# Later first-trip schedule for splitting the expert weights, with three staging slots and all low-part subtractions on GpSimd

A Trainium2 kernel in raw Bass, reviewed for correctness before it was run.

## The reference

~~~python
import numpy as np
import jax
import jax.numpy as jnp
def _softmax(x, axis=-1):
    return jax.nn.softmax(x, axis=axis)
def _gelu(x):
    return jax.nn.gelu(x, approximate=True)
def _silu(x):
    return jax.nn.silu(x)
def _sigmoid(x):
    return jax.nn.sigmoid(x)
def _layernorm(x, axis=-1, eps=1e-05):
    m = jnp.mean(x, axis=axis, keepdims=True)
    v = jnp.var(x, axis=axis, keepdims=True)
    return (x - m) / jnp.sqrt(v + eps)
def _scatter_add(tgt, idx, src, axis=0):
    return tgt.at[idx].add(src)
def _segment_sum(src, seg, n):
    return jax.ops.segment_sum(src, seg, n)
kernel_name = 'mk_vit_tower_cls_d1_tok_img1024_r4_31c033'
def setup_inputs(seed: int=0):
    np.random.seed(seed)
    _w = jnp.asarray
    def _rec_inputs():
        import jax
        import jax.numpy as jnp
        _rk = jax.random.key(seed)
        x = -0.00016672 + 0.999947 * jax.random.normal(jax.random.fold_in(_rk, 1), (64, 3, 96, 96), jnp.float32)
        cls_tok = 0.02 * jax.random.normal(jax.random.fold_in(_rk, 5), (1, 1, 256), jnp.float32)
        return (x, cls_tok)
    x, cls_tok = _rec_inputs()
    def _L0_tok_setup():
        import jax, jax.numpy as jnp
        import numpy as np
        IMAGE_SIZE = 96
        PATCH = 16
        N_EMBD = 256
        C = 3
        N_PATCHES = (IMAGE_SIZE // PATCH) ** 2
        PATCH_DIM = C * PATCH * PATCH
        key = jax.random.key(seed)
        kx, kw, kb, kp = jax.random.split(key, 4)
        B = 64
        x = jax.random.normal(kx, (B, C, IMAGE_SIZE, IMAGE_SIZE), dtype=jnp.float32)
        bound = 1.0 / np.sqrt(PATCH_DIM)
        W = jax.random.uniform(kw, (N_EMBD, PATCH_DIM), minval=-bound, maxval=bound, dtype=jnp.float32)
        b = jax.random.uniform(kb, (N_EMBD,), minval=-bound, maxval=bound, dtype=jnp.float32)
        pos_embd = jax.random.normal(kp, (1, N_PATCHES, N_EMBD), dtype=jnp.float32) * 0.02
        return {'x': x, 'W': W, 'b': b, 'pos_embd': pos_embd}
    _L0_tok_all = _L0_tok_setup()
    _L0_tok_in = {k: v for k, v in _L0_tok_all.items() if k in ('W', 'b', 'pos_embd')}
    del _L0_tok_all
    def _L0_attn_setup():
        import jax, jax.numpy as jnp
        import numpy as np
        EMB = 256
        HEADS = 16
        ATT = EMB // HEADS
        key = jax.random.key(seed)
        ks = jax.random.split(key, 5)
        s = 1.0 / np.sqrt(EMB)
        return {'x': jax.random.normal(ks[0], (4, 512, EMB), dtype=jnp.float32), 'Wq': jax.random.uniform(ks[1], (EMB, HEADS * ATT), jnp.float32, -s, s), 'Wk': jax.random.uniform(ks[2], (EMB, HEADS * ATT), jnp.float32, -s, s), 'Wv': jax.random.uniform(ks[3], (EMB, HEADS * ATT), jnp.float32, -s, s), 'Wo': jax.random.uniform(ks[4], (HEADS * ATT, EMB), jnp.float32, -s, s)}
    _L0_attn_all = _L0_attn_setup()
    _L0_attn_in = {k: v for k, v in _L0_attn_all.items() if k in ('Wq', 'Wk', 'Wv', 'Wo')}
    del _L0_attn_all
    def _L0_ffn_setup():
        import jax, jax.numpy as jnp
        import numpy as np
        DIM = 256
        INTER = 128
        E = 16
        TOPK = 4
        N_GROUPS = 4
        TOPK_GROUPS = 2
        ROUTE_SCALE = 1.0
        INIT_STD = 0.02
        B, S = (2, 256)
        key = jax.random.key(seed)
        ks = jax.random.split(key, 8)
        return {'x': jax.random.normal(ks[0], (B, S, DIM), jnp.float32), 'gate_w': jax.random.normal(ks[1], (E, DIM), jnp.float32) * INIT_STD, 'gate_bias': jnp.zeros((E,), jnp.float32), 'w1': jax.random.normal(ks[2], (E, INTER, DIM), jnp.float32) * INIT_STD, 'w2': jax.random.normal(ks[3], (E, DIM, INTER), jnp.float32) * INIT_STD, 'w3': jax.random.normal(ks[4], (E, INTER, DIM), jnp.float32) * INIT_STD, 'ws1': jax.random.normal(ks[5], (INTER, DIM), jnp.float32) * INIT_STD, 'ws2': jax.random.normal(ks[6], (DIM, INTER), jnp.float32) * INIT_STD, 'ws3': jax.random.normal(ks[7], (INTER, DIM), jnp.float32) * INIT_STD}
    _L0_ffn_all = _L0_ffn_setup()
    _L0_ffn_in = {k: v for k, v in _L0_ffn_all.items() if k in ('gate_w', 'gate_bias', 'w1', 'w2', 'w3', 'ws1', 'ws2', 'ws3')}
    del _L0_ffn_all
    return {'x': x, 'cls_tok': cls_tok, 'L0_tok_W': _L0_tok_in['W'], 'L0_tok_b': _L0_tok_in['b'], 'L0_tok_pos_embd': _L0_tok_in['pos_embd'], 'L0_attn_Wq': _L0_attn_in['Wq'], 'L0_attn_Wk': _L0_attn_in['Wk'], 'L0_attn_Wv': _L0_attn_in['Wv'], 'L0_attn_Wo': _L0_attn_in['Wo'], 'L0_ffn_gate_w': _L0_ffn_in['gate_w'], 'L0_ffn_gate_bias': _L0_ffn_in['gate_bias'], 'L0_ffn_w1': _L0_ffn_in['w1'], 'L0_ffn_w2': _L0_ffn_in['w2'], 'L0_ffn_w3': _L0_ffn_in['w3'], 'L0_ffn_ws1': _L0_ffn_in['ws1'], 'L0_ffn_ws2': _L0_ffn_in['ws2'], 'L0_ffn_ws3': _L0_ffn_in['ws3']}
def reference(x, cls_tok, L0_tok_W, L0_tok_b, L0_tok_pos_embd, L0_attn_Wq, L0_attn_Wk, L0_attn_Wv, L0_attn_Wo, L0_ffn_gate_w, L0_ffn_gate_bias, L0_ffn_w1, L0_ffn_w2, L0_ffn_w3, L0_ffn_ws1, L0_ffn_ws2, L0_ffn_ws3):
    import jax
    import jax.numpy as jnp
    def _L0_tok_ref(x, W, b, pos_embd):
        import jax, jax.numpy as jnp
        import numpy as np
        IMAGE_SIZE = 96
        PATCH = 16
        N_EMBD = 256
        C = 3
        N_PATCHES = (IMAGE_SIZE // PATCH) ** 2
        PATCH_DIM = C * PATCH * PATCH
        B, Cc, H, Wd = x.shape
        p = PATCH
        Hp, Wp = (H // p, Wd // p)
        patches = x.reshape(B, Cc, Hp, p, Wp, p)
        patches = patches.transpose(0, 2, 4, 1, 3, 5)
        patches = patches.reshape(B, Hp * Wp, Cc * p * p)
        out = jnp.einsum('bnd,ed->bne', patches, W) + b + pos_embd
        return out
    def _L0_attn_ref(x, Wq, Wk, Wv, Wo):
        import jax, jax.numpy as jnp
        import numpy as np
        EMB = 256
        HEADS = 16
        ATT = EMB // HEADS
        b, t, _ = x.shape
        h, d = (HEADS, ATT)
        scale = d ** (-0.25)
        q = (x @ Wq).reshape(b, t, h, d) * scale
        k = (x @ Wk).reshape(b, t, h, d) * scale
        v = (x @ Wv).reshape(b, t, h, d)
        dot = jnp.einsum('bqhd,bkhd->bhqk', q, k)
        causal = jnp.tril(jnp.ones((t, t), dtype=bool))
        dot = jnp.where(causal[None, None], dot, -jnp.inf)
        attn = jax.nn.softmax(dot, axis=-1)
        out = jnp.einsum('bhqk,bkhd->bqhd', attn, v).reshape(b, t, h * d)
        return out @ Wo
    def _L0_ffn_ref(x, gate_w, gate_bias, w1, w2, w3, ws1, ws2, ws3):
        import jax, jax.numpy as jnp
        import numpy as np
        DIM = 256
        INTER = 128
        E = 16
        TOPK = 4
        N_GROUPS = 4
        TOPK_GROUPS = 2
        ROUTE_SCALE = 1.0
        INIT_STD = 0.02
        B, S = (2, 256)
        Bx, Sx, D = x.shape
        T = Bx * Sx
        xf = x.reshape(T, D)
        scores = jax.nn.sigmoid(xf @ gate_w.T)
        original_scores = scores
        s = scores + gate_bias
        sg = s.reshape(T, N_GROUPS, E // N_GROUPS)
        group_scores = sg.max(axis=-1)
        _, gidx = jax.lax.top_k(group_scores, TOPK_GROUPS)
        keep = jnp.zeros((T, N_GROUPS), bool).at[jnp.arange(T)[:, None], gidx].set(True)
        s_masked = jnp.where(keep[:, :, None], sg, -jnp.inf).reshape(T, E)
        _, idx = jax.lax.top_k(s_masked, TOPK)
        weights = jnp.take_along_axis(original_scores, idx, axis=1) * ROUTE_SCALE
        comb = jnp.zeros((T, E), x.dtype).at[jnp.arange(T)[:, None], idx].add(weights)
        h1 = jnp.einsum('td,eid->tei', xf, w1)
        h3 = jnp.einsum('td,eid->tei', xf, w3)
        h = jax.nn.silu(h1) * h3
        y = jnp.einsum('tei,edi,te->td', h, w2, comb)
        z = jax.nn.silu(xf @ ws1.T) * (xf @ ws3.T) @ ws2.T
        return (y + z).reshape(Bx, Sx, D)
    h = _L0_tok_ref(x, L0_tok_W, L0_tok_b, L0_tok_pos_embd)
    h = jnp.concatenate([jnp.broadcast_to(cls_tok, (h.shape[0], 1, h.shape[2])), h], axis=1)
    h = h + _L0_attn_ref(_layernorm(h, axis=-1), L0_attn_Wq, L0_attn_Wk, L0_attn_Wv, L0_attn_Wo)
    h = h + _L0_ffn_ref(_layernorm(h, axis=-1), L0_ffn_gate_w, L0_ffn_gate_bias, L0_ffn_w1, L0_ffn_w2, L0_ffn_w3, L0_ffn_ws1, L0_ffn_ws2, L0_ffn_ws3)
    return h
_drawn_inputs = setup_inputs
def setup_inputs(seed=0):
    import zlib
    import numpy as np
    out = dict(_drawn_inputs(seed))
    spreads = {'L0_ffn_gate_bias': (0.0, 1.299)}
    factors = {'L0_ffn_gate_w': 25.277, 'L0_ffn_ws1': 2.84, 'L0_ffn_ws2': 2.797, 'L0_ffn_ws3': 2.787}
    for name, (base, spread) in spreads.items():
        noise = np.random.default_rng([zlib.crc32(name.encode()), seed]).standard_normal(out[name].shape)
        drawn = base * np.exp(spread * noise) if base else spread * noise
        out[name] = jnp.asarray(drawn.astype(out[name].dtype))
    for name, factor in factors.items():
        out[name] = (out[name] * factor).astype(out[name].dtype)
    return out
~~~

## The kernel before

This version passed the check below.

Parts that the change does not touch are left out, as marked.

~~~python
from contextlib import ExitStack
import numpy as np
import concourse.bass as bass
from concourse import mybir
ALU = mybir.AluOpType
ACT = mybir.ActivationFunctionType
AX = mybir.AxisListType
F32 = mybir.dt.float32
F32R = mybir.dt.float32r
BF16 = mybir.dt.bfloat16
P = 128
B, N, D = 64, 37, 256
HEADS, HD = 16, 16
PC = 6
E, TOPK = 16, 4
GROUPS, TOPG = 4, 2
ITERS = 8
IMGS = B // ITERS
TOK = IMGS * N
TILES = -(-TOK // P)
ROWS = [min(P, TOK - P * t) for t in range(TILES)]
PAIRS = IMGS // 2
HG = 8
NE = E + 1
EPS = 1e-5
NEG = -1e30
SPAN = 64 + N
FILL = {"next": 1, "norm1": 1, "v": 1, "att0a": 1, "att0b": 1, "att1a": 1, "att1b": 1, "att2a": 1, "att2b": 1,
        "att3a": 1, "att3b": 1, "att4a": 1, "att4b": 1, "wo": 1, "norm2": 1, "turn2": 1,
        "route0": 1, "route1": 1, "route2": 1}
assert sum(FILL.values()) == NE + 2
SPLIT = {"turn1": (0, 1, 2), "v": (3,), "att0a": (4,), "att0b": (5,), "att1a": (6,), "att1b": (7, 8), "att2a": (9,),
         "att2b": (10, 11), "att3a": (12,), "att3b": (13, 14), "att4a": (15,), "att4b": (16,)}
assert sum(SPLIT.values(), ()) == tuple(range(NE))
def build(nc, xT, wpT, pos, bias, wqkvo, gateT, gbias, wexp, ident, causal, hmask, vmask, below, out, comb_dram):
    with ExitStack() as ctx:
        def sb(name, shape, dt=F32):
            return ctx.enter_context(nc.sbuf_tensor(name, shape, dt))
        wp_s = sb("wp_s", [P, PC, D])
        tab = sb("tab", [P, TILES, D])
        w_s = sb("w_s", [P, 4, 2, D])
        gate_s = sb("gate_s", [P, 2, E])
        gb_s = sb("gb_s", [P, TILES, E])
        wexp_h = sb("wexp_h", [P, NE, 6, P], F32R)
        wexp_l = sb("wexp_l", [P, NE, 6, P], F32R)
        id_s = sb("id_s", [P, P])
        idb_s = sb("idb_s", [P, SPAN], BF16)
        causal_s = sb("causal_s", [P, HG, N], BF16)
        hmask_s = sb("hmask_s", [P, HG])
        vmask_s = sb("vmask_s", [2 * N, 2])
        below_s = sb("below_s", [P, E, E])
        half_s = sb("half_s", [P, 1])
        eps_s = sb("eps_s", [P, 1])
        shared_s = sb("shared_s", [P, 1])
        x_s = sb("x_s", [P, PC, TOK])
        h_nat = sb("h_nat", [P, TILES, D])
        xn = sb("xn", [P, TILES, D])
        h2 = sb("h2", [P, TILES, D])
        hnT = h2[:].rearrange("p t d -> p (t d)")[:, 0:2 * TOK].rearrange("p (c t) -> p c t", c=2)
        turn = sb("turn", [P, 4 * TOK])
        tT = turn[:, 0:2 * TOK].rearrange("p (c t) -> p c t", c=2)
        v_sb = turn[0:2 * N, 0:PAIRS * D].rearrange("p (m d) -> p m d", d=D)
        st = sb("st", [P, 2, TILES, 6])
        mv = sb("mv", [P, 2, TILES, 2])
        ve = sb("ve", [P, 2, TILES])
        rstd = sb("rstd", [P, 2, TILES])
        qT = sb("qT", [P, 2, IMGS, N])
        kT = sb("kT", [P, 2, IMGS, N])
        oT = qT[:].rearrange("p g m t -> p g (m t)")
        work = sb("work", [P, 4 * HG * N + 2 * HEADS * N])
        bdk = work[:, 0:4 * HG * N].rearrange("p (g m n) -> p g m n", g=2, m=2)
        ex = work[:, 4 * HG * N:].rearrange("p (b h k) -> p b h k", b=2, h=HEADS)
        ecmp = work[:, 0:2 * TILES * E * E].rearrange("p (s t e f) -> p s t e f", s=2, t=TILES, e=E)
        causal_f = work[:, 0:HG * N].rearrange("p (h k) -> p h k", h=HG)
        tmp = sb("tmp", [P, 12 * P])
        th, s1, us, gs = (tmp[:, TOK * n:TOK * n + TOK] for n in range(4))
        bdv = sb("bdv", [2 * N, IMGS, D])
        nmax = sb("nmax", [P, 2, HEADS])
        rsum = sb("rsum", [P, 2, HEADS])
        rinv = sb("rinv", [P, 2, HEADS])
        ptT = sb("ptT", [2 * N, 8, 2, N])
        lg = sb("lg", [P, TILES, E])
        lg1 = sb("lg1", [P, TILES, E])
        sc = sb("sc", [P, TILES, E])
        biased = sb("biased", [P, TILES, E])
        gmax = sb("gmax", [P, TILES, GROUPS])
        gcmp = sb("gcmp", [P, 2, TILES, GROUPS, GROUPS])
        grank = sb("grank", [P, TILES, GROUPS])
        keep = sb("keep", [P, TILES, GROUPS])
        kneg = sb("kneg", [P, TILES, GROUPS])
        sm = sb("sm", [P, TILES, E])
        rank = sb("rank", [P, TILES, E])
        comb = sb("comb", [P, TILES, E])
        combT = sb("combT", [E, TOK])
        x_h = sb("x_h", [P, 2, 2, TOK], F32R)
        x_l = sb("x_l", [P, 2, 2, TOK], F32R)
        h2T = sb("h2T", [P, 2, 2, TOK])
        cb = sb("cb", [P, 2, 2, TOK])
        raw = [a.rearrange("p (c q) -> p c q", c=6) for a in
               (tmp[:, 0:6 * P], tmp[:, 6 * P:12 * P], cb[:].rearrange("p b e t -> p (b e t)")[:, 0:6 * P],
                h2T[:].rearrange("p b c t -> p (b c t)")[:, 0:6 * P])]
        SLOTS = len(raw)
        g_h = sb("g_h", [P, 2, TOK], F32R)
        g_l = sb("g_l", [P, 2, TOK], F32R)
        yo = sb("yo", [P, 2, TOK])
        front = [ctx.enter_context(nc.psum_tensor(f"front{b}", [P, 512], F32)) for b in range(4)]
        ps_h1, ps_h3, ps_y0, ps_y1 = (ctx.enter_context(nc.psum_tensor(n, [P, 512], F32))
                                      for n in ("ps_h1", "ps_h3", "ps_y0", "ps_y1"))
        names = """x_in w_in raw_in0 raw_in1 raw_in2 raw_in3 raw_h raw_l0 raw_l1 tab_sum init
        banks_zero wp_in table_in v_ok v_in patched h_ok h_stat h_agg h_var h_rstd xn_ok xT_ps hnT_ok qk_ps qk_ok v_ps bdv_ok
        bdk0 bdk1 s_ps s_max s_sub s_exp s_sum s_inv s_norm pt_ps pt_ok o_ps o_ok
        wo_ps h2_ok h2_stat h2_agg h2_var h2_rstd x2_ok t2_ps t2_ok xh_ok xl_ok lg_ps lg_exp
        route_step comb_ok ct_ps ct_ok cb_stored cb_in0 cb_in1
        h1_ps h3_ps th_ok s1_ok u_ok y_out g_ok gh_ok gl_ok y_ps yo_ok stored""".split()
        S = {n: ctx.enter_context(nc.semaphore(n)) for n in names}
        block = ctx.enter_context(nc.Block())
        TABLE_LOADS = 3
        CONST_LOADS = 7
        INITS = 6
        ROUTE_STEPS = 18
        PATCH_BANKS = (2, 3, 0)
        def tile(t):
            return slice(P * t, P * t + ROWS[t])
        def parity(buf, i):
            return buf[:, bass.ds(i % 2, 1)].rearrange("p b c t -> p (b c) t")
        def passes(slot):
            before = 0
            for name, n in FILL.items():
                if name == slot:
                    return range(before - 1, before - 1 + n)
                before += n
            return range(0)
        @block.sync
        def _(sp):
            sp.dma_start(wp_s[:], wpT).then_inc(S["wp_in"], 16)
            for dst, src in ((tab[:], pos), (h2[:], bias), (id_s[:], ident)):
                sp.dma_start(dst, src).then_inc(S["table_in"], 16)
            for dst, src in ((w_s[:], wqkvo), (causal_f, causal), (hmask_s[:], hmask), (vmask_s[:], vmask), (gate_s[:], gateT),
                             (gb_s[:], gbias), (below_s[:], below)):
                sp.dma_start(dst, src).then_inc(S["w_in"], 16)
            def load_experts(es):
                for e in es:
                    if e >= SLOTS:
                        sp.wait_ge(S[f"raw_l{e % 2}"], (e - SLOTS) // 2 + 1)
                    sp.dma_start(raw[e % SLOTS], wexp[:, e]).then_inc(S[f"raw_in{e % SLOTS}"], 16)
            def values(i):
                sp.wait_ge(S["v_ok"], (i + 1) * PAIRS)
                for r in range(2):
                    for im in range(2):
                        sp.dma_start(bdv[N * r:N * r + N].rearrange("t (p m) d -> t p m d", m=2)[:, :, im],
                                     v_sb[N * im:N * im + N]).then_inc(S["v_in"], 16)
            def next_images(i):
                sp.wait_ge(S["patched"], (i + 1) * TILES)
                sp.dma_start(x_s[:], xT[bass.ds(i + 1, 1)].rearrange("i p c t -> p (i c) t")) \
                    .then_inc(S["x_in"], 16)
            def weights_rows(i, first):
                sp.wait_ge(S["ct_ok"], i + 1)
                sp.dma_start(comb_dram[bass.ds(i, 1)].rearrange("i e t -> (i e) t"), combT[:]) \
                    .then_inc(S["cb_stored"], 16)
                if not first:
                    sp.wait_ge(S["yo_ok"], i)
                    sp.dma_start(out[:, :, bass.ds((i - 1) * TOK, TOK)], yo[:]).then_inc(S["stored"], 16)
                sp.wait_ge(S["cb_stored"], (i + 1) * 16)
            def spread(i, q, first):
                if q >= 2:
                    sp.wait_ge(S["g_ok"], i * NE + 2 * q - 1)
                elif not first:
                    sp.wait_ge(S["g_ok"], (i - 1) * NE + NE - 2 + 2 * q)
                src = comb_dram[bass.ds(i, 1), 2 * q:2 * q + 2].rearrange("i e t -> i (e t)")
                sp.dma_start(cb[:, q % 2].rearrange("p e t -> p (e t)"), src.to_broadcast([P, 2 * TOK])) \
                    .then_inc(S[f"cb_in{q % 2}"], 16)
            def iteration(i, first, more):
                weights_rows(i, first)
                for q in range(2):
                    spread(i, q, first)
                values(i + 1)
                if more:
                    next_images(i + 1)
                for q in range(2, E // 2):
                    spread(i, q, first)
            sp.sem_inc(S["stored"], 16)
            load_experts(range(SLOTS + 2))
            values(0)
            load_experts(range(SLOTS + 2, NE))
            next_images(0)
            for odd in range(2):
                sp.wait_ge(S[f"raw_l{odd}"], (NE + 1 - odd) // 2)
            iteration(0, True, True)
            with sp.Fori(1, ITERS - 2) as i:
                iteration(i, False, True)
            iteration(ITERS - 2, False, False)
            weights_rows(ITERS - 1, False)
            for q in range(E // 2):
                spread(ITERS - 1, q, False)
            for slot in range(2):
                sp.wait_ge(S[f"cb_in{slot}"], 16 * ITERS * E // 4)
            sp.wait_ge(S["yo_ok"], ITERS)
            sp.dma_start(out[:, :, (ITERS - 1) * TOK:ITERS * TOK], yo[:]).then_inc(S["stored"], 16)
            sp.wait_ge(S["stored"], 16 * (ITERS + 1))
        @block.gpsimd
        def _(pool):
            pool.memset(half_s[:], -0.5).then_inc(S["init"], 1)
            pool.memset(eps_s[:], EPS).then_inc(S["init"], 1)
            pool.memset(shared_s[:], 0.5).then_inc(S["init"], 1)
            pool.wait_ge(S["init"], INITS)
            pool.wait_ge(S["w_in"], 16 * CONST_LOADS)
            def weigh(j, k):
                pool.wait_ge(S["u_ok"], j * NE + k + 1)
                if k >= 1:
                    q = (k - 1) // 2
                    pool.wait_ge(S[f"cb_in{q % 2}"], 16 * (j * (E // 4) + q // 2 + 1))
                if k >= 1:
                    pool.wait_ge(S["gl_ok"], j * NE + k)
                weights = cb[:, (k - 1) // 2 % 2, (k - 1) % 2] if k else shared_s[:].to_broadcast([P, TOK])
                pool.tensor_tensor(gs, us, weights, ALU.mult).then_inc(S["g_ok"], 1)
            def experts(j, slot):
                if j is None:
                    for e in SPLIT.get(slot, ()):
                        if e % 2 == 0:
                            pool.wait_ge(S["raw_h"], e + 1)
                            pool.tensor_tensor(wexp_l[:, e], raw[e % SLOTS], wexp_h[:, e].bitcast(F32),
                                               ALU.subtract).then_inc(S["raw_l0"], 1)
                else:
                    for k in passes(slot):
                        if k + 1 < NE:
                            weigh(j, k + 1)
                    if slot == "route2":
                        pool.wait_ge(S["y_out"], j + 1)
                        pool.tensor_tensor(yo[:], yo[:], parity(h2T, j), ALU.add).then_inc(S["yo_ok"], 1)
            def rstds(i, which, tiles, agg, var, done):
                for t in tiles:
                    r = ROWS[t]
                    pool.wait_ge(S[agg], i * TILES + t + 1)
                    pool.tensor_tensor(ve[0:r, which, t:t + 1], mv[0:r, which, t, 1:2], eps_s[0:r],
                                       ALU.add).then_inc(S[var], 1)
                    pool.wait_ge(S[var], i * TILES + t + 1)
                    pool.tensor_tensor(rstd[0:r, which, t:t + 1], ve[0:r, which, t:t + 1], half_s[0:r],
                                       ALU.pow).then_inc(S[done], 1)
            def iteration(i, j, more):
                for slot in ("norm1", "turn1"):
                    experts(j, slot)
                def heads_apart(p):
                    if p == 0:
                        pool.wait_ge(S["qk_ok"], i * 4 + 4)
                    else:
                        pool.wait_ge(S["s_ps"], i * PAIRS + p)
                    pool.tensor_tensor(
                        bdk[:, 1].rearrange("p m (h k) -> p m h k", h=HG),
                        kT[:, 1, 2 * p:2 * p + 2, None, :].to_broadcast([P, 2, HG, N]),
                        hmask_s[:, None, :, None].to_broadcast([P, 2, HG, N]),
                        ALU.mult).then_inc(S["bdk1"], 1)
                heads_apart(0)
                experts(j, "v")
                for p in range(PAIRS + 1):
                    if p + 1 < PAIRS:
                        heads_apart(p + 1)
                    experts(j, f"att{p}a")
                    if p < PAIRS:
                        pool.wait_ge(S["s_inv"], i * PAIRS + p + 1)
                        pool.tensor_tensor(ex[0:SPAN, p % 2], ex[0:SPAN, p % 2],
                                           rinv[0:SPAN, p % 2, :, None].to_broadcast([SPAN, HEADS, N]),
                                           ALU.mult).then_inc(S["s_norm"], 1)
                    experts(j, f"att{p}b")
                experts(j, "wo")
                rstds(i, 1, range(TILES), "h2_agg", "h2_var", "h2_rstd")
                for slot in ("norm2", "turn2", "route0", "route1"):
                    experts(j, slot)
                if more:
                    rstds(i + 1, 0, range(2), "h_agg", "h_var", "h_rstd")
                experts(j, "route2")
                experts(i, "next")
                if more:
                    rstds(i + 1, 0, range(2, TILES), "h_agg", "h_var", "h_rstd")
            rstds(0, 0, range(TILES), "h_agg", "h_var", "h_rstd")
            iteration(0, None, True)
            with pool.Fori(1, ITERS - 1) as i:
                iteration(i, i - 1, True)
            iteration(ITERS - 1, ITERS - 2, False)
            for slot in list(FILL)[1:]:
                experts(ITERS - 1, slot)
        @block.scalar
        def _(act):
            act.dma_start(x_s[:], xT[0]).then_inc(S["x_in"], 16)
            def experts(j, slot):
                if j is None:
                    for e in SPLIT.get(slot, ()):
                        act.wait_ge(S[f"raw_in{e % SLOTS}"], 16 * (e // SLOTS + 1))
                        act.activation(wexp_h[:, e], raw[e % SLOTS], ACT.Copy).then_inc(S["raw_h"], 1)
                else:
                    for k in passes(slot):
                        if k + 1 < NE:
                            act.wait_ge(S["h1_ps"], j * NE + k + 2)
                            if k >= 0:
                                act.wait_ge(S["s1_ok"], j * NE + k + 1)
                            act.activation(th, ps_h1[:, 0:TOK], ACT.Tanh, scale=0.5).then_inc(S["th_ok"], 1)
                        if 0 <= k < NE:
                            act.wait_ge(S["g_ok"], j * NE + k + 1)
                            if k >= 2:
                                act.wait_ge(S["y_ps"], j * NE + k - 1)
                            act.activation(g_h[:, k % 2], gs, ACT.Copy).then_inc(S["gh_ok"], 1)
                    if slot == "route2":
                        act.wait_ge(S["y_ps"], (j + 1) * NE)
                        act.wait_ge(S["stored"], 16 * (j + 1))
                        act.activation(yo[:, 0], ps_y0[:, 0:TOK], ACT.Copy)
                        act.activation(yo[:, 1], ps_y1[:, 0:TOK], ACT.Copy).then_inc(S["y_out"], 1)
            def iteration(i, j):
                experts(j, "norm1")
                for t in range(TILES):
                    act.wait_ge(S["xT_ps"], i * TILES + t + 1)
                    act.activation(hnT[:, :, tile(t)],
                                   front[2 + t % 2][:, 0:2 * P].rearrange("p (c t) -> p c t", c=2)[:, :, 0:ROWS[t]],
                                   ACT.Copy).then_inc(S["hnT_ok"], 1)
                experts(j, "turn1")
                for n in range(4):
                    g, is_k = divmod(n, 2)
                    act.wait_ge(S["qk_ps"], i * 4 + n + 1)
                    act.activation((kT if is_k else qT)[:, g], front[n][:, 0:TOK].rearrange("p (m t) -> p m t", t=N),
                                   ACT.Copy, scale=1.0 if is_k else HD ** -0.5).then_inc(S["qk_ok"], 1)
                for p in range(PAIRS):
                    act.wait_ge(S["v_ps"], i * PAIRS + p + 1)
                    act.activation(v_sb[:, p], front[p][0:2 * N, 0:D], ACT.Copy).then_inc(S["v_ok"], 1)
                experts(j, "v")
                for p in range(PAIRS + 1):
                    experts(j, f"att{p}a")
                    if p < PAIRS:
                        act.wait_ge(S["s_sub"], i * PAIRS + p + 1)
                        act.activation(ex[0:SPAN, p % 2], ex[0:SPAN, p % 2], ACT.Exp).then_inc(S["s_exp"], 1)
                    if p >= 1:
                        q = p - 1
                        for hf in range(2):
                            act.wait_ge(S["pt_ps"], (i * PAIRS + q) * 2 + hf + 1)
                            act.activation(
                                ptT[:, 4 * hf:4 * hf + 4],
                                front[2 + hf][0:2 * N, :].rearrange("p (c m t) -> p c m t", c=4, m=2)[:, :, :, 0:N],
                                ACT.Copy).then_inc(S["pt_ok"], 1)
                    if p < PAIRS:
                        act.wait_ge(S["v_in"], (i + 1) * 64)
                        for odd in range(2):
                            vals = bdv[:, 2 * p:2 * p + 2].rearrange("t m (g o d) -> t (m g) o d", o=2, d=HD)[:, :, odd]
                            act.activation(vals, vals, ACT.Copy, scale=vmask_s[:, odd:odd + 1]).then_inc(S["bdv_ok"], 1)
                    experts(j, f"att{p}b")
                experts(j, "wo")
                experts(j, "norm2")
                if j is None:
                    act.wait_ge(S["raw_l1"], NE // 2)
                for t in range(TILES):
                    act.wait_ge(S["t2_ps"], i * TILES + t + 1)
                    turned = front[2 + t % 2][:].rearrange("p (c t) -> p c t", c=4)[:, :, 0:ROWS[t]]
                    act.activation(tT[:, :, tile(t)], turned[:, 2:4], ACT.Copy).then_inc(S["t2_ok"], 1)
                    act.activation(parity(h2T, i)[:, :, tile(t)], turned[:, 0:2], ACT.Copy).then_inc(S["t2_ok"], 1)
                act.wait_ge(S["w_in"], 16 * CONST_LOADS)
                act.wait_ge(S["t2_ok"], (i + 1) * TILES * 2)
                act.activation(parity(x_h, i), tT, ACT.Copy).then_inc(S["xh_ok"], 1)
                experts(j, "turn2")
                act.wait_ge(S["lg_ps"], i + 1)
                act.activation(lg[:], front[0][:, 0:TILES * E].rearrange("p (t e) -> p t e", e=E), ACT.Exp,
                               scale=-1.0).then_inc(S["lg_exp"], 1)
                for slot in ("route0", "route1", "route2"):
                    experts(j, slot)
                experts(i, "next")
                act.wait_ge(S["ct_ps"], i + 1)
                act.activation(combT[:], front[1][0:E, 0:TOK], ACT.Copy).then_inc(S["ct_ok"], 1)
            iteration(0, None)
            with act.Fori(1, ITERS) as i:
                iteration(i, i - 1)
            for slot in list(FILL)[1:]:
                experts(ITERS - 1, slot)
        @block.vector
        def _(dve):
            for b in front:
                dve.memset(b[:], 0.0).then_inc(S["banks_zero"], 1)
            dve.memset(xn[:], 0.0).then_inc(S["init"], 1)
            dve.wait_ge(S["table_in"], 16 * TABLE_LOADS)
            dve.tensor_tensor(tab[:], tab[:], h2[:], ALU.add).then_inc(S["tab_sum"], 1)
            dve.wait_ge(S["w_in"], 16 * CONST_LOADS)
            dve.tensor_copy(idb_s[:], id_s[:, 0:SPAN]).then_inc(S["init"], 1)
            dve.tensor_copy(causal_s[:], causal_f).then_inc(S["init"], 1)
            dve.wait_ge(S["tab_sum"], 1)
            def experts(j, slot):
                if j is None:
                    for e in SPLIT.get(slot, ()):
                        if e % 2 == 1:
                            dve.wait_ge(S["raw_h"], e + 1)
                            dve.tensor_tensor(wexp_l[:, e], raw[e % SLOTS], wexp_h[:, e].bitcast(F32),
                                              ALU.subtract).then_inc(S["raw_l1"], 1)
                    return
                for k in passes(slot):
                    if k + 1 < NE:
                        dve.wait_ge(S["th_ok"], j * NE + k + 2)
                        if k >= 0:
                            dve.wait_ge(S["u_ok"], j * NE + k + 1)
                        dve.scalar_tensor_tensor(s1, th, 1.0, ps_h1[:, 0:TOK], ALU.add,
                                                 ALU.mult).then_inc(S["s1_ok"], 1)
                    if 0 <= k < NE:
                        dve.wait_ge(S["gh_ok"], j * NE + k + 1)
                        if k >= 2:
                            dve.wait_ge(S["y_ps"], j * NE + k - 1)
                        dve.tensor_tensor(g_l[:, k % 2], gs, g_h[:, k % 2].bitcast(F32),
                                          ALU.subtract).then_inc(S["gl_ok"], 1)
                    if k + 1 < NE:
                        dve.wait_ge(S["s1_ok"], j * NE + k + 2)
                        dve.wait_ge(S["h3_ps"], j * NE + k + 2)
                        if k >= 0:
                            dve.wait_ge(S["g_ok"], j * NE + k + 1)
                        dve.tensor_tensor(us, s1, ps_h3[:, 0:TOK],
                                          ALU.mult).then_inc(S["u_ok"], 1)
            def norm_stats(i, t, which, bank, ps, other, res, pre):
                r = ROWS[t]
                dve.wait_ge(S[ps], i * TILES + t + 1)
                dve.tensor_tensor(res[0:r, t], front[bank][0:r, 0:D], other[0:r, t],
                                  ALU.add).then_inc(S[pre + "_ok"], 1)
                dve.wait_ge(S[pre + "_ok"], i * TILES + t + 1)
                dve.bn_stats(st[0:r, which, t], res[0:r, t]).then_inc(S[pre + "_stat"], 1)
                dve.wait_ge(S["w_in"], 16 * CONST_LOADS)
                dve.wait_ge(S[pre + "_stat"], i * TILES + t + 1)
                dve.bn_aggr(mv[0:r, which, t], st[0:r, which, t]).then_inc(S[pre + "_agg"], 1)
            def norm_apply(i, which, res, pre, done):
                for t in range(TILES):
                    r = ROWS[t]
                    dve.wait_ge(S[pre + "_agg"], i * TILES + t + 1)
                    dve.wait_ge(S[pre + "_rstd"], i * TILES + t + 1)
                    dve.tensor_scalar(xn[0:r, t], res[0:r, t], mv[0:r, which, t, 0:1],
                                      rstd[0:r, which, t:t + 1], ALU.subtract, ALU.mult).then_inc(S[done], 1)
            def embed_stats(i, t):
                norm_stats(i, t, 0, PATCH_BANKS[t], "patched", tab, h_nat, "h")
            def embed_apply(i):
                norm_apply(i, 0, h_nat, "h", "xn_ok")
            def iteration(i, j, more):
                experts(j, "norm1")
                experts(j, "turn1")
                def heads_apart(p):
                    if p == 0:
                        dve.wait_ge(S["qk_ok"], i * 4 + 4)
                    if p >= 1:
                        dve.wait_ge(S["s_ps"], i * PAIRS + p)
                    dve.tensor_tensor(
                        bdk[:, 0].rearrange("p m (h k) -> p m h k", h=HG),
                        kT[:, 0, 2 * p:2 * p + 2, None, :].to_broadcast([P, 2, HG, N]),
                        hmask_s[:, None, :, None].to_broadcast([P, 2, HG, N]),
                        ALU.mult).then_inc(S["bdk0"], 1)
                heads_apart(0)
                experts(j, "v")
                for p in range(PAIRS + 1):
                    if p < PAIRS:
                        dve.wait_ge(S["s_ps"], i * PAIRS + p + 1)
                        for g in range(2):
                            a = dve.tensor_reduce(nmax[0:SPAN, p % 2, HG * g:HG * g + HG],
                                                  front[g][0:SPAN, 0:HG * N].rearrange("p (h k) -> p h k", h=HG),
                                                  AX.X, ALU.max, negate=True)
                        a.then_inc(S["s_max"], 1)
                        dve.wait_ge(S["s_max"], i * PAIRS + p + 1)
                        if p >= 2:
                            dve.wait_ge(S["pt_ps"], (i * PAIRS + p - 1) * 2)
                        for g in range(2):
                            a = dve.tensor_tensor(
                                ex[0:SPAN, p % 2, HG * g:HG * g + HG],
                                front[g][0:SPAN, 0:HG * N].rearrange("p (h k) -> p h k", h=HG),
                                nmax[0:SPAN, p % 2, HG * g:HG * g + HG, None].to_broadcast([SPAN, HG, N]), ALU.add)
                        a.then_inc(S["s_sub"], 1)
                    experts(j, f"att{p}a")
                    if p + 1 < PAIRS:
                        heads_apart(p + 1)
                    if p < PAIRS:
                        dve.wait_ge(S["s_exp"], i * PAIRS + p + 1)
                        dve.tensor_reduce(rsum[0:SPAN, p % 2], ex[0:SPAN, p % 2], AX.X,
                                          ALU.add).then_inc(S["s_sum"], 1)
# ... lines 467 to 478 left out
                norm_apply(i, 1, h2, "h2", "x2_ok")
                experts(j, "norm2")
                dve.wait_ge(S["w_in"], 16 * CONST_LOADS)
                dve.wait_ge(S["xh_ok"], i + 1)
                dve.tensor_tensor(parity(x_l, i), tT, parity(x_h, i).bitcast(F32),
                                  ALU.subtract).then_inc(S["xl_ok"], 1)
                experts(j, "turn2")
                r = i * ROUTE_STEPS
                dve.wait_ge(S["lg_exp"], i + 1)
# ... lines 488 to 507 left out
                dve.wait_ge(S["route_step"], r + 8)
                if j is not None and more:
                    embed_stats(i + 1, 0)
                experts(j, "route0")
                dve.tensor_scalar(keep[:], grank[:], float(TOPG), None, ALU.is_lt).then_inc(S["route_step"], 1)
                dve.wait_ge(S["route_step"], r + 9)
# ... lines 514 to 522 left out
                dve.wait_ge(S["route_step"], r + 12)
                experts(j, "route1")
                mine = sm[:, :, :, None].to_broadcast([P, TILES, E, E])
                other = sm[:, :, None, :].to_broadcast([P, TILES, E, E])
# ... lines 527 to 531 left out
                dve.wait_ge(S["route_step"], r + 14)
                if j is None:
                    embed_stats(i + 1, 0)
                if more:
# ... lines 536 to 558 left out
        def _(pe):
# ... lines 560 to 564 left out
            pe.wait_ge(S["banks_zero"], len(front))
            pe.wait_ge(S["x_in"], 16)
            pe.wait_ge(S["wp_in"], 16)
            for t in range(TILES):
                patch(t)
            pe.wait_ge(S["w_in"], 16 * CONST_LOADS)
            pe.wait_ge(S["init"], INITS)
            def split_product(o, stat_h, stat_l, mov_h, mov_l, first, last):
                pe.matmul(o, stat_h, mov_h, start=first, stop=False)
                pe.matmul(o, stat_h, mov_l, start=False, stop=False)
                return pe.matmul(o, stat_l, mov_h, start=False, stop=last)
            def up(j, k):
                for w, o in ((0, ps_h1), (1, ps_h3)):
# ... lines 578 to 581 left out
                    for d in range(2):
                        c = 2 * w + d
                        m = split_product(o[:, 0:TOK], wexp_h[:, k, c], wexp_l[:, k, c],
                                          parity(x_h, j)[:, d], parity(x_l, j)[:, d], d == 0, d == 1)
                    m.then_inc(S["h3_ps" if w else "h1_ps"], 1)
            def down(j, k):
                pe.wait_ge(S["gl_ok"], j * NE + k + 1)
                for d, o in ((0, ps_y0), (1, ps_y1)):
                    m = split_product(o[:, 0:TOK], wexp_h[:, k, 4 + d], wexp_l[:, k, 4 + d],
                                      g_h[:, k % 2], g_l[:, k % 2], k == 0, k == NE - 1)
                m.then_inc(S["y_ps"], 1)
            def experts(j, slot):
                if j is None:
                    return
                for k in passes(slot):
# ... lines 597 to 602 left out
            def iteration(i, j, more):
                experts(j, "norm1")
                for t in range(TILES):
# ... lines 606 to 610 left out
                    m.then_inc(S["xT_ps"], 1)
                experts(j, "turn1")
                pe.wait_ge(S["hnT_ok"], (i + 1) * TILES)
                for n in range(4):
                    g, is_k = divmod(n, 2)
                    if n == 1 and j is not None:
                        pe.wait_ge(S["ct_ok"], i)
                    for c in range(2):
# ... lines 619 to 670 left out
                for t in range(TILES):
# ... lines 672 to 676 left out
                    m.then_inc(S["wo_ps"], 1)
                experts(j, "norm2")
                for t in range(TILES):
                    pe.wait_ge(S["x2_ok"], i * TILES + t + 1)
# ... lines 681 to 686 left out
                    m.then_inc(S["t2_ps"], 1)
                experts(j, "turn2")
                pe.wait_ge(S["t2_ok"], (i + 1) * TILES * 2)
                for t in range(TILES):
# ... lines 691 to 694 left out
                if more:
                    pe.wait_ge(S["x_in"], (i + 2) * 16)
                    patch(0)
                experts(j, "route0")
                if more:
                    patch(1)
                experts(j, "route1")
                if more:
                    pe.wait_ge(S["lg_exp"], i + 1)
# ... lines 704 to 716 left out
def _lay_out(inp):
# ... lines 718 to 724 left out
    G = x.shape[-1] // 16
# ... lines 726 to 741 left out
    return {
        "xT": xT, "wpT": rows(inp["L0_tok_W"].T), "pos": tiled(np.tile(pos, (IMGS, 1))),
        "bias": tiled(np.tile(bias, (IMGS, 1))), "wqkvo": wqkvo, "gateT": rows(inp["L0_ffn_gate_w"].T),
# ... lines 745 to 751 left out
def kernel(**inputs):
# ... lines 753 to 757 left out
    for name, a in laid.items():
        a = np.ascontiguousarray(a)
        arrays[f"in_{name}_dram"] = a
        args.append(nc.dram_tensor(f"in_{name}_dram", a.shape, mybir.dt.from_np(a.dtype), kind="ExternalInput").ap())
    args.append(nc.dram_tensor("out_dram", (P, 2, B * N), F32, kind="ExternalOutput").ap())
    args.append(nc.dram_tensor("token_weights", (ITERS, E, TOK), F32, kind="Internal").ap())
# ... lines 764 to 768 left out
~~~

## The change

During the first group of images, the kernel splits every expert's weights into a rounded high part and a low remainder, so that later matmuls can use the pair. This version spreads the 17 splits from `turn1` to `route1`, where the first trip has idle time. All low-part subtractions now run on GpSimd, so VectorE is free for attention and routing. Staging drops to three slots in `tmp` and `cb`, which releases `h2T`. One counter `raw_l` replaces the odd/even pair, and the next image load is issued before most expert loads.

~~~diff
--- before.py
+++ after.py
@@ -28,10 +28,9 @@
 FILL = {"next": 1, "norm1": 1, "v": 1, "att0a": 1, "att0b": 1, "att1a": 1, "att1b": 1, "att2a": 1, "att2b": 1,
         "att3a": 1, "att3b": 1, "att4a": 1, "att4b": 1, "wo": 1, "norm2": 1, "turn2": 1,
         "route0": 1, "route1": 1, "route2": 1}
 assert sum(FILL.values()) == NE + 2
-SPLIT = {"turn1": (0, 1, 2), "v": (3,), "att0a": (4,), "att0b": (5,), "att1a": (6,), "att1b": (7, 8), "att2a": (9,),
-         "att2b": (10, 11), "att3a": (12,), "att3b": (13, 14), "att4a": (15,), "att4b": (16,)}
+SPLIT = {'turn1': (0, 1, 2), 'att0b': (3,), 'att1b': (4,), 'att2b': (5,), 'att3b': (6,), 'att4b': (7, 8), 'norm2': (9, 10), 'turn2': (11, 12), 'route0': (13, 14), 'route1': (15, 16)}
 assert sum(SPLIT.values(), ()) == tuple(range(NE))
 def build(nc, xT, wpT, pos, bias, wqkvo, gateT, gbias, wexp, ident, causal, hmask, vmask, below, out, comb_dram):
     with ExitStack() as ctx:
         def sb(name, shape, dt=F32):
@@ -96,18 +95,17 @@
         x_l = sb("x_l", [P, 2, 2, TOK], F32R)
         h2T = sb("h2T", [P, 2, 2, TOK])
         cb = sb("cb", [P, 2, 2, TOK])
         raw = [a.rearrange("p (c q) -> p c q", c=6) for a in
-               (tmp[:, 0:6 * P], tmp[:, 6 * P:12 * P], cb[:].rearrange("p b e t -> p (b e t)")[:, 0:6 * P],
-                h2T[:].rearrange("p b c t -> p (b c t)")[:, 0:6 * P])]
+               (tmp[:, 0:6 * P], tmp[:, 6 * P:12 * P], cb[:].rearrange("p b e t -> p (b e t)")[:, 0:6 * P])]
         SLOTS = len(raw)
         g_h = sb("g_h", [P, 2, TOK], F32R)
         g_l = sb("g_l", [P, 2, TOK], F32R)
         yo = sb("yo", [P, 2, TOK])
         front = [ctx.enter_context(nc.psum_tensor(f"front{b}", [P, 512], F32)) for b in range(4)]
         ps_h1, ps_h3, ps_y0, ps_y1 = (ctx.enter_context(nc.psum_tensor(n, [P, 512], F32))
                                       for n in ("ps_h1", "ps_h3", "ps_y0", "ps_y1"))
-        names = """x_in w_in raw_in0 raw_in1 raw_in2 raw_in3 raw_h raw_l0 raw_l1 tab_sum init
+        names = """x_in w_in raw_in0 raw_in1 raw_in2 raw_h raw_l tab_sum init
         banks_zero wp_in table_in v_ok v_in patched h_ok h_stat h_agg h_var h_rstd xn_ok xT_ps hnT_ok qk_ps qk_ok v_ps bdv_ok
         bdk0 bdk1 s_ps s_max s_sub s_exp s_sum s_inv s_norm pt_ps pt_ok o_ps o_ok
         wo_ps h2_ok h2_stat h2_agg h2_var h2_rstd x2_ok t2_ps t2_ok xh_ok xl_ok lg_ps lg_exp
         route_step comb_ok ct_ps ct_ok cb_stored cb_in0 cb_in1
@@ -140,9 +138,9 @@
                 sp.dma_start(dst, src).then_inc(S["w_in"], 16)
             def load_experts(es):
                 for e in es:
                     if e >= SLOTS:
-                        sp.wait_ge(S[f"raw_l{e % 2}"], (e - SLOTS) // 2 + 1)
+                        sp.wait_ge(S["raw_l"], e - SLOTS + 1)
                     sp.dma_start(raw[e % SLOTS], wexp[:, e]).then_inc(S[f"raw_in{e % SLOTS}"], 16)
             def values(i):
                 sp.wait_ge(S["v_ok"], (i + 1) * PAIRS)
                 for r in range(2):
@@ -180,12 +178,12 @@
                     spread(i, q, first)
             sp.sem_inc(S["stored"], 16)
             load_experts(range(SLOTS + 2))
             values(0)
-            load_experts(range(SLOTS + 2, NE))
+            load_experts(range(SLOTS + 2, 2 * SLOTS))
             next_images(0)
-            for odd in range(2):
-                sp.wait_ge(S[f"raw_l{odd}"], (NE + 1 - odd) // 2)
+            load_experts(range(2 * SLOTS, NE))
+            sp.wait_ge(S["raw_l"], NE)
             iteration(0, True, True)
             with sp.Fori(1, ITERS - 2) as i:
                 iteration(i, False, True)
             iteration(ITERS - 2, False, False)
@@ -215,12 +213,11 @@
                 pool.tensor_tensor(gs, us, weights, ALU.mult).then_inc(S["g_ok"], 1)
             def experts(j, slot):
                 if j is None:
                     for e in SPLIT.get(slot, ()):
-                        if e % 2 == 0:
-                            pool.wait_ge(S["raw_h"], e + 1)
-                            pool.tensor_tensor(wexp_l[:, e], raw[e % SLOTS], wexp_h[:, e].bitcast(F32),
-                                               ALU.subtract).then_inc(S["raw_l0"], 1)
+                        pool.wait_ge(S["raw_h"], e + 1)
+                        pool.tensor_tensor(wexp_l[:, e], raw[e % SLOTS], wexp_h[:, e].bitcast(F32),
+                                           ALU.subtract).then_inc(S["raw_l"], 1)
                 else:
                     for k in passes(slot):
                         if k + 1 < NE:
                             weigh(j, k + 1)
@@ -340,10 +337,8 @@
                             act.activation(vals, vals, ACT.Copy, scale=vmask_s[:, odd:odd + 1]).then_inc(S["bdv_ok"], 1)
                     experts(j, f"att{p}b")
                 experts(j, "wo")
                 experts(j, "norm2")
-                if j is None:
-                    act.wait_ge(S["raw_l1"], NE // 2)
                 for t in range(TILES):
                     act.wait_ge(S["t2_ps"], i * TILES + t + 1)
                     turned = front[2 + t % 2][:].rearrange("p (c t) -> p c t", c=4)[:, :, 0:ROWS[t]]
                     act.activation(tT[:, :, tile(t)], turned[:, 2:4], ACT.Copy).then_inc(S["t2_ok"], 1)
@@ -377,13 +372,8 @@
             dve.tensor_copy(causal_s[:], causal_f).then_inc(S["init"], 1)
             dve.wait_ge(S["tab_sum"], 1)
             def experts(j, slot):
                 if j is None:
-                    for e in SPLIT.get(slot, ()):
-                        if e % 2 == 1:
-                            dve.wait_ge(S["raw_h"], e + 1)
-                            dve.tensor_tensor(wexp_l[:, e], raw[e % SLOTS], wexp_h[:, e].bitcast(F32),
-                                              ALU.subtract).then_inc(S["raw_l1"], 1)
                     return
                 for k in passes(slot):
                     if k + 1 < NE:
                         dve.wait_ge(S["th_ok"], j * NE + k + 2)
~~~

## The check

The check is the build for the chip, then a run in the instruction-level simulator with its race detector on. The run must end, and the outputs must be finite and agree with the reference within bounds. The ways it can end:

A. it passes
B. a data race: two accesses to the same memory (SBUF, PSUM or DRAM) that nothing orders, a PSUM bank conflict among them
C. a semaphore race: a wait that different increments can meet, or an increment or clear that is not ordered with a wait and can change what the wait sees
D. deadlock or hang: instructions wait on each other for ever, whether the build finds the cycle, the simulator stops, or the run times out
E. NaN or inf turns up in an output or on the way
F. wrong values: finite, but they differ from the reference by more than the check allows
G. a read of memory that was never written or still holds another tile's data, or an access out of bounds
H. the build refuses the kernel: no space, an operand or instruction that the hardware rules do not allow, or a check of the builder such as low-precision accumulation
I. the chip stops the program with an error

## The review, before the run

**Staging slots and reloads: safe.** ScalarE copies `raw[e % SLOTS]` and increments `raw_h`. GpSimd waits `raw_h >= e + 1`, subtracts, and increments `raw_l`. SP reloads the slot after `sp.wait_ge(S["raw_l"], e - SLOTS + 1)`, so expert e-3 has been read by both engines. Only GpSimd increments `raw_l`, in order, up to 17. `raw_in0..2` have one DMA in flight each, and `16 * (e // SLOTS + 1)` matches.

**Deadlock: none found.**
- Experts 3 and 4 need `raw_l` 1 and 2, which `turn1` supplies.
- Expert 5 needs 3, also from `turn1`, and follows `values(0)`.
- Expert 10 in `norm2` needs 8, which is expert 7 in `att4b`, ahead of GpSimd's second `rstds`.
- Expert 12 in `turn2` needs 10, which is expert 9 in `norm2`.
- Experts 15 and 16 need 13 and 14, which are experts 12 and 13.
- Every dependency points backwards.
- `next_images(0)` needs only `patched >= 3`, and it precedes the loads that depend on late slots.

**`cb` as slot 2: safe.** SP waits `raw_l >= NE` before `iteration(0, True, True)`, so no `spread` can land on staged weights.

**`h2T`: safe.** It is no longer staged, so removing ScalarE's `raw_l1` wait is right.

**`wexp_h` and `wexp_l` into TensorE: safe as far as shown.**
- Experts 0 to 2 are split in `turn1`, ahead of `bdk1`.
- `down(0, 0)` waits `gl_ok`, which follows `g_ok` from `weigh(0, 0)`, and that follows all splits in GpSimd's order.
- From expert 3 on, the `up` calls follow `down(0, 0)` in TensorE's order.

**`tmp` as slots 0 and 1: least trust.** `raw[0]` is `tmp[:, 0:768]` and `raw[1]` is `tmp[:, 768:1536]`. With TOK = 296 the working tiles share those bytes: `th` is 0:296, `s1` 296:592, `us` 592:888 and `gs` 888:1184. Expert 15 uses slot 0 and expert 16 uses slot 1. Both are now split in `route1`, the last slot with splits before `experts(0, "next")`.

In `next`, k = -1. ScalarE writes `th` after `act.wait_ge(S["h1_ps"], j * NE + k + 2)`, which is `h1_ps >= 1`. The `s1_ok` wait is skipped. VectorE writes `s1` after `th_ok >= 1`, and `us` after `s1_ok` and `h3_ps`; its `g_ok` wait is skipped by `if k >= 0`.

None of these waits comes from GpSimd. `h1_ps` 1 comes from `up(0, 0)`, which needs the split activations and expert 0. The left-out TensorE lines cannot wait on `raw_l`, because they are unchanged and that name is new.

After `route1`, GpSimd signals only `h_rstd` for the next images and then `g_ok`. `g_ok` follows `u_ok`, so it is too late. `embed_apply(1)` needs tile 2's `rstd`, produced after GpSimd's `next`, so it cannot precede VectorE's `next` either. `raw_l >= 17` is waited on only by SP.

So GpSimd's reads of `raw[0]` for expert 15 are unordered against the `th`, `s1` and `us` writes. Its read of `raw[1]` for expert 16 is unordered against `us`, over columns 768:888.

The timing is also close. ScalarE's copy of expert 16 releases both GpSimd's subtraction and ScalarE's own `th`. By the Trainium skill's GPSIMD Engine Reference, a two-input op costs about 2.6 cycles per element, so 768 elements take roughly 1.7 µs. `th` and `s1` together take about 0.9 µs, so `us` can start while the subtraction is running.

The old schedule closed this. Its last GpSimd split was in `att4b`, before `h2_rstd`, which leads through `x2_ok` and `t2_ps` to ScalarE. VectorE's splits also preceded `x2_ok`. The new splits fall after that chain, and no wait replaces it.

**Numerics, shapes and dtypes:** unchanged. All slots are 768 fp32 columns, and `cb` has 1184.

A 12%, B 79%, C 1%, D 3%, E 1%, F 3%, G 0.5%, H 0.4%, I 0.1%.

Forecast: B

## The result

The version failed with a data race.

~~~text
RaceCondition: Single-core race (core 0)
WRITE(tmp) without proper synchronization with prior op READ(tmp) which is Pool instruction #44, but this WRITE is only synchronized with Pool instructions through #42.
Prior Instruction I-364 :  PL TensorTensor wait:S[raw_h]>=16 out=[dt.float32r@wexp_l_set+11520:[[13056, 128], [1, 768]]] in=[dt.float32@tmp_set:[[1536, 128], [1, 768]], dt.float32@wexp_h_set+11520:[[13056, 128], [1, 768]]] op=AluOpType.subtract  update:S[raw_l]++1
Current Instruction I-864 : ACT Activation wait:S[h1_ps]>=1 out=[dt.float32@tmp_set:[[1536, 128], [1, 296]]] in=[dt.float32@ps_h1_set:[[512, 128], [1, 296]], 0, 0.5, 0] func=ActivationFunctionType.Tanh  update:S[th_ok]++1
~~~

## The repair

A later version passed the same check. Against the failing version:

~~~diff
--- before.py
+++ after.py
@@ -346,18 +346,20 @@
                 act.wait_ge(S["w_in"], 16 * CONST_LOADS)
                 act.wait_ge(S["t2_ok"], (i + 1) * TILES * 2)
                 act.activation(parity(x_h, i), tT, ACT.Copy).then_inc(S["xh_ok"], 1)
                 experts(j, "turn2")
                 act.wait_ge(S["lg_ps"], i + 1)
                 act.activation(lg[:], front[0][:, 0:TILES * E].rearrange("p (t e) -> p t e", e=E), ACT.Exp,
                                scale=-1.0).then_inc(S["lg_exp"], 1)
                 for slot in ("route0", "route1", "route2"):
                     experts(j, slot)
+                if j is None:
+                    act.wait_ge(S["raw_l"], NE)
                 experts(i, "next")
                 act.wait_ge(S["ct_ps"], i + 1)
                 act.activation(combT[:], front[1][0:E, 0:TOK], ACT.Copy).then_inc(S["ct_ok"], 1)
             iteration(0, None)
             with act.Fori(1, ITERS) as i:
                 iteration(i, i - 1)
             for slot in list(FILL)[1:]:
                 experts(ITERS - 1, slot)
         @block.vector
~~~

## Why

**The two accesses.** The tool names a GpSimd read of `tmp` and a ScalarE write of `tmp`.

The read waits `S[raw_h]>=16`, so `e + 1 = 16` and the expert is 15. Its output offset 11520 is 15 × 768, which agrees. `15 % 3 = 0`, so it reads `raw[0]`, that is `tmp[:, 0:6 * P]`, columns 0:768.

The write is a Tanh of 296 columns at offset 0 that waits `S[h1_ps]>=1`. It is `act.activation(th, ps_h1[:, 0:TOK], ACT.Tanh, scale=0.5)` in `experts(0, "next")`. There `passes("next")` gives k = -1, and `j * NE + k + 2` is 1. `th` is `tmp` columns 0:296, so it overwrites bytes that the subtraction of expert 15 reads.

**What orders them.** Nothing does. The write's only wait is on `h1_ps`; `if k >= 0` skips the `s1_ok` wait. `h1_ps` comes from TensorE, whose `up(0, 0)` uses expert 0 and the split activations. It says nothing of experts 15 and 16.

The message puts ScalarE's knowledge of GpSimd at #42, with the read at #44. This fits the reload chain. SP loads expert 16 after `raw_l >= 16 - 3 + 1 = 14`, which means expert 13 is done. ScalarE waits for that load before it copies expert 16. The splits of 13, 14 and 15 follow one another on GpSimd, so if 15 is #44 then 13 is #42. The base of the numbering is not shown.

**How the change opened it.** The old schedule's last splits were in `att4a` and `att4b`, ahead of GpSimd's `h2_rstd` and VectorE's `x2_ok`. Those lead through `t2_ps` to ScalarE, long before `next`. ScalarE also had `act.wait_ge(S["raw_l1"], NE // 2)`. The new schedule puts experts 15 and 16 in `route1`, past that chain, and removes the wait. In the failing version only SP waits on `raw_l`, which protects `cb` and the reloads but not the working tiles in `tmp`.

**The repair.** Its only lines are `if j is None:` and `act.wait_ge(S["raw_l"], NE)`, placed before `experts(i, "next")`. `raw_l` reaches 17 only when GpSimd has finished all 17 subtractions, so the first `th` write follows every read of the staged weights.

One wait on ScalarE also covers the other working tiles:
- `s1` (296:592) is written by VectorE after `th_ok`.
- `us` (592:888) is written after `s1_ok`. It overlaps both `raw[0]` and, over 768:888, `raw[1]`.
- `gs` (888:1184) is written by GpSimd after `u_ok`.

The wait cannot block itself. ScalarE issues its copies of experts 15 and 16 in `route1`, ahead of it, and GpSimd's last subtractions wait only on those. `j is None` limits it to the first trip, the only one that stages weights.

This is a cure: it supplies the missing order between reader and writer. The repair has no unrelated lines. Restoring a full wait at the old place, before the `t2_ps` loop, would not serve. ScalarE's copies of experts 11 to 16 come after it in its own order, so `raw_l` could never reach 17 there (not run).

**Not settled.** The message shows one pair. The overlaps of `s1` and `us` follow from the code and were not reported. Whether values would have been wrong in that run is not shown.

## On a chip

It can do harm: the Trainium skill's architecture overview says that engines run independently and that unsynced access to the same memory is a real hazard. If `th`, `s1` or `us` lands before GpSimd has read those columns, `wexp_l` of expert 15 or 16 keeps wrong low parts for all later trips, and nothing in the kernel checks for it. Whether it happens depends on timing; no chip run is shown.

## The review in hindsight

The review was right. What decided it was laying `th`, `s1`, `us` and `gs` over `raw[0]` and `raw[1]` column by column, and then listing every wait on the path into `next`. "None of these waits comes from GpSimd" and "`raw_l >= 17` is waited on only by SP" are the fault, and the tool reported the first of the pairs named.

It also explained why the old schedule was safe, through `h2_rstd`, `x2_ok` and `t2_ps`, so the move past that chain was what mattered.

One step was left short. The review did not work out how far ScalarE is ordered behind GpSimd. The reload wait for expert 16 gives `raw_l >= 14`, which shows that experts 0 to 13 are covered and exactly 15 and 16 are exposed in `tmp`. The timing paragraph was not needed for a race verdict, which rests on missing order.

## What to carry to other kernels

When work that reads a shared buffer is moved later, find the first later write to each byte of that buffer and follow its waits back to the last reader. A chain that used to order them by passing through the reader's engine may now leave before the reader runs. A counter that guards reloads of a staging slot orders the engine that waits on it, and other engines only as far as a chain of waits carries that count to them; another engine that reuses the same bytes under another name needs its own wait, or a chain, that reaches the last read. Check first-iteration branches such as `if k >= 0`, since they drop waits that later iterations have.
